# Starting the inner layer norm's residual and variances at the end of layer 0, with re-cut norm chunks and a matching redo in the dense fallback

A Trainium2 kernel in raw Bass, reviewed for correctness before it was run.

## The reference

~~~python
import numpy as np
import jax
import jax.numpy as jnp
def _softmax(x, axis=-1):
    return jax.nn.softmax(x, axis=axis)
def _gelu(x):
    return jax.nn.gelu(x, approximate=True)
def _silu(x):
    return jax.nn.silu(x)
def _sigmoid(x):
    return jax.nn.sigmoid(x)
def _layernorm(x, axis=-1, eps=1e-5):
    m = jnp.mean(x, axis=axis, keepdims=True)
    v = jnp.var(x, axis=axis, keepdims=True)
    return (x - m) / jnp.sqrt(v + eps)
def _scatter_add(tgt, idx, src, axis=0):
    return tgt.at[idx].add(src)
def _segment_sum(src, seg, n):
    return jax.ops.segment_sum(src, seg, n)
kernel_name = 'mk_adj_resnorm_d2_adj_128_1c81bb'
def setup_inputs(seed: int = 0):
    np.random.seed(seed)
    _w = jnp.asarray
    def _rec_inputs():
        import jax
        import jax.numpy as jnp
        _gk = jax.random.key(seed)
        x = -0.003407 + 1.001 * jax.random.normal(jax.random.fold_in(_gk, 1), (2708, 128), jnp.float32)
        _a = jax.random.bernoulli(jax.random.fold_in(_gk, 2), 0.0014771, (2708, 2708))
        _a = jnp.logical_or(_a, jnp.swapaxes(_a, -1, -2))
        _a = jnp.logical_or(_a, jnp.eye(2708, dtype=bool))
        _af = _a.astype(jnp.float32)
        _af = _af * jax.random.uniform(jax.random.fold_in(_gk, 3), (2708, 2708), jnp.float32, 0.05, 1)
        adj = _af
        return x, adj
    x, adj = _rec_inputs()
    def _L0_gnn_setup():
        import jax, jax.numpy as jnp
        import numpy as np
        LN_EPS = 1e-05
        key = jax.random.key(seed)
        ks = jax.random.split(key, 6)
        N, D = (1024, 128)
        return {'node_feats': jax.random.normal(ks[0], (N, D), dtype=jnp.float32), 'adj': jax.random.uniform(ks[1], (N, N), dtype=jnp.float32), 'msg_w': jax.random.normal(ks[2], (D, 2 * D), dtype=jnp.float32) * 0.05, 'msg_b': jax.random.normal(ks[3], (D,), dtype=jnp.float32) * 0.05, 'upd_w': jax.random.normal(ks[4], (D, 2 * D), dtype=jnp.float32) * 0.05, 'upd_b': jax.random.normal(ks[5], (D,), dtype=jnp.float32) * 0.05, 'ln_w': jnp.ones((D,), dtype=jnp.float32), 'ln_b': jnp.zeros((D,), dtype=jnp.float32)}
    _L0_gnn_all = _L0_gnn_setup()
    _L0_gnn_in = {k: v for k, v in _L0_gnn_all.items() if k in ('msg_w', 'msg_b', 'upd_w', 'upd_b', 'ln_w', 'ln_b', )}
    del _L0_gnn_all
    def _L1_gnn_setup():
        import jax, jax.numpy as jnp
        import numpy as np
        N, IN, H, C = (4096, 128, 4, 32)
        HC = H * C
        EDGE_P = 0.008
        def _linear_params(key, fan_in, fan_out, bias=True):
            k1, k2 = jax.random.split(key)
            lim = 1.0 / np.sqrt(fan_in)
            W = jax.random.uniform(k1, (fan_in, fan_out), jnp.float32, -lim, lim)
            if not bias:
                return W
            b = jax.random.uniform(k2, (fan_out,), jnp.float32, -lim, lim)
            return (W, b)
        def _transformer_conv(x, adj, Wq, bq, Wk, bk, Wv, bv, Ws, bs, Wb):
            n = x.shape[0]
            q = (x @ Wq + bq).reshape(n, H, C)
            k = (x @ Wk + bk).reshape(n, H, C)
            v = (x @ Wv + bv).reshape(n, H, C)
            attn = jnp.einsum('nhc,mhc->hnm', q, k) / np.float32(np.sqrt(C))
            mask = adj == 0.0
            neg = jnp.where(mask[None], -jnp.inf, attn)
            m = jnp.max(neg, axis=-1, keepdims=True)
            all_inf = jnp.isneginf(m)
            e = jnp.where(mask[None], 0.0, jnp.exp(neg - jnp.where(all_inf, 0.0, m)))
            denom = jnp.sum(e, axis=-1, keepdims=True)
            alpha = e / jnp.where(denom == 0.0, 1.0, denom)
            out = jnp.einsum('hnm,mhc->hnc', alpha, v)
            out = jnp.transpose(out, (1, 2, 0)).reshape(n, C * H)
            x_r = x @ Ws + bs
            beta = jax.nn.sigmoid(jnp.concatenate([out, x_r, out - x_r], axis=-1) @ Wb)
            return beta * x_r + (1.0 - beta) * out
        key = jax.random.key(seed)
        ks = jax.random.split(key, 7)
        x = jax.random.normal(ks[0], (N, IN), jnp.float32)
        adj = (jax.random.uniform(ks[1], (N, N)) < EDGE_P).astype(jnp.float32)
        Wq, bq = _linear_params(ks[2], IN, HC)
        Wk, bk = _linear_params(ks[3], IN, HC)
        Wv, bv = _linear_params(ks[4], IN, HC)
        Ws, bs = _linear_params(ks[5], IN, HC)
        Wb = _linear_params(ks[6], 3 * HC, 1, bias=False)
        return dict(x=x, adj=adj, Wq=Wq, bq=bq, Wk=Wk, bk=bk, Wv=Wv, bv=bv, Ws=Ws, bs=bs, Wb=Wb)
    _L1_gnn_all = _L1_gnn_setup()
    _L1_gnn_in = {k: v for k, v in _L1_gnn_all.items() if k in ('Wq', 'bq', 'Wk', 'bk', 'Wv', 'bv', 'Ws', 'bs', 'Wb', )}
    del _L1_gnn_all
    return {
        "x": x,
        "adj": adj,
        "L0_gnn_msg_w": _L0_gnn_in["msg_w"],
        "L0_gnn_msg_b": _L0_gnn_in["msg_b"],
        "L0_gnn_upd_w": _L0_gnn_in["upd_w"],
        "L0_gnn_upd_b": _L0_gnn_in["upd_b"],
        "L0_gnn_ln_w": _L0_gnn_in["ln_w"],
        "L0_gnn_ln_b": _L0_gnn_in["ln_b"],
        "L1_gnn_Wq": _L1_gnn_in["Wq"],
        "L1_gnn_bq": _L1_gnn_in["bq"],
        "L1_gnn_Wk": _L1_gnn_in["Wk"],
        "L1_gnn_bk": _L1_gnn_in["bk"],
        "L1_gnn_Wv": _L1_gnn_in["Wv"],
        "L1_gnn_bv": _L1_gnn_in["bv"],
        "L1_gnn_Ws": _L1_gnn_in["Ws"],
        "L1_gnn_bs": _L1_gnn_in["bs"],
        "L1_gnn_Wb": _L1_gnn_in["Wb"],
    }
def reference(x, adj, L0_gnn_msg_w, L0_gnn_msg_b, L0_gnn_upd_w, L0_gnn_upd_b, L0_gnn_ln_w, L0_gnn_ln_b, L1_gnn_Wq, L1_gnn_bq, L1_gnn_Wk, L1_gnn_bk, L1_gnn_Wv, L1_gnn_bv, L1_gnn_Ws, L1_gnn_bs, L1_gnn_Wb):
    import jax
    import jax.numpy as jnp
    def _L0_gnn_ref(node_feats, adj, msg_w, msg_b, upd_w, upd_b, ln_w, ln_b):
        import jax, jax.numpy as jnp
        import numpy as np
        LN_EPS = 1e-05
        D = node_feats.shape[-1]
        s = node_feats @ msg_w[:, :D].T
        d = node_feats @ msg_w[:, D:].T
        messages = jax.nn.gelu(s[:, None, :] + d[None, :, :] + msg_b, approximate=False)
        aggregated = jnp.einsum('ijd,ij->id', messages, adj)
        combined = jnp.concatenate([node_feats, aggregated], axis=-1)
        new_feats = combined @ upd_w.T + upd_b
        h = jax.nn.gelu(new_feats, approximate=False) + node_feats
        mu = jnp.mean(h, axis=-1, keepdims=True)
        var = jnp.var(h, axis=-1, keepdims=True)
        return (h - mu) / jnp.sqrt(var + LN_EPS) * ln_w + ln_b
    def _L1_gnn_ref(x, adj, Wq, bq, Wk, bk, Wv, bv, Ws, bs, Wb):
        import jax, jax.numpy as jnp
        import numpy as np
        N, IN, H, C = (4096, 128, 4, 32)
        HC = H * C
        EDGE_P = 0.008
        def _linear_params(key, fan_in, fan_out, bias=True):
            k1, k2 = jax.random.split(key)
            lim = 1.0 / np.sqrt(fan_in)
            W = jax.random.uniform(k1, (fan_in, fan_out), jnp.float32, -lim, lim)
            if not bias:
                return W
            b = jax.random.uniform(k2, (fan_out,), jnp.float32, -lim, lim)
            return (W, b)
        def _transformer_conv(x, adj, Wq, bq, Wk, bk, Wv, bv, Ws, bs, Wb):
            n = x.shape[0]
            q = (x @ Wq + bq).reshape(n, H, C)
            k = (x @ Wk + bk).reshape(n, H, C)
            v = (x @ Wv + bv).reshape(n, H, C)
            attn = jnp.einsum('nhc,mhc->hnm', q, k) / np.float32(np.sqrt(C))
            mask = adj == 0.0
            neg = jnp.where(mask[None], -jnp.inf, attn)
            m = jnp.max(neg, axis=-1, keepdims=True)
            all_inf = jnp.isneginf(m)
            e = jnp.where(mask[None], 0.0, jnp.exp(neg - jnp.where(all_inf, 0.0, m)))
            denom = jnp.sum(e, axis=-1, keepdims=True)
            alpha = e / jnp.where(denom == 0.0, 1.0, denom)
            out = jnp.einsum('hnm,mhc->hnc', alpha, v)
            out = jnp.transpose(out, (1, 2, 0)).reshape(n, C * H)
            x_r = x @ Ws + bs
            beta = jax.nn.sigmoid(jnp.concatenate([out, x_r, out - x_r], axis=-1) @ Wb)
            return beta * x_r + (1.0 - beta) * out
        return _transformer_conv(x, adj, Wq, bq, Wk, bk, Wv, bv, Ws, bs, Wb)
    x = _layernorm(x + _L0_gnn_ref(x, adj, L0_gnn_msg_w, L0_gnn_msg_b, L0_gnn_upd_w, L0_gnn_upd_b, L0_gnn_ln_w, L0_gnn_ln_b), axis=-1)
    x = _layernorm(x + _L1_gnn_ref(x, adj, L1_gnn_Wq, L1_gnn_bq, L1_gnn_Wk, L1_gnn_bk, L1_gnn_Wv, L1_gnn_bv, L1_gnn_Ws, L1_gnn_bs, L1_gnn_Wb), axis=-1)
    return x
_drawn_inputs = setup_inputs
def setup_inputs(seed=0):
    import zlib
    import numpy as np
    out = dict(_drawn_inputs(seed))
    spreads = {'L0_gnn_ln_w': (1.0, 0.2), 'L0_gnn_ln_b': (0.0, 0.1)}
    factors = {'L0_gnn_upd_b': 2.907, 'L1_gnn_bq': 8.0, 'L1_gnn_bk': 8.0}
    for name, (base, spread) in spreads.items():
        noise = np.random.default_rng([zlib.crc32(name.encode()), seed]).standard_normal(out[name].shape)
        drawn = base * np.exp(spread * noise) if base else spread * noise
        out[name] = jnp.asarray(drawn.astype(out[name].dtype))
    for name, factor in factors.items():
        out[name] = (out[name] * factor).astype(out[name].dtype)
    return out
~~~

## The kernel before

This version passed the check below.

Parts that the change does not touch are left out, as marked.

~~~python
import concourse.bass as bass
from concourse import mybir
from contextlib import ExitStack
ALU = mybir.AluOpType
ACT = mybir.ActivationFunctionType
F32 = mybir.dt.float32
BF16 = mybir.dt.bfloat16
I32 = mybir.dt.int32
U32 = mybir.dt.uint32
AX = mybir.AxisListType
N = 2708
D = 128
H, HC = 4, 32
R = 124
T = -(-N // R)
RL = N - (T - 1) * R
PAIRS = T // 2
BW = 2 * R
NB = -(-N // BW)
CAND = 8 * NB
SLOTS = 24
G = 10
E = G * 128
WIDE = 128
PAY = 3
GAP = 256 - BW
EPS = 1e-5
SCALE = float(HC) ** -0.5
NEG = -1.0e30
assert T % 2 == 0 and R < 128 and BW <= 256 and NB + 1 <= 15
class Count:
    def __init__(self, eng, sem, passed=None):
        self.eng, self.sem, self.passed, self.n, self.base = eng, sem, passed, 0, 0
    def did(self, instruction):
# ... lines 35 to 37 left out
    def at(self, mark):
        self.eng.wait_ge(self.sem, self.base + mark)
    def last(self):
        self.at(self.n)
# ... lines 42 to 44 left out
def outcome(v, order, numerators, denominators, att_read, reads, wg, zx, skip, b, z_ready):
# ... lines 46 to 49 left out
    v.tensor_tensor(b.att[:].rearrange("p (c h) -> p h c", h=H), numerators.rearrange("p (h c) -> p h c", c=HC),
                    b.rden[:].unsqueeze(2).to_broadcast([R, H, HC]), ALU.mult).then_inc(att_read, 1)
    order.eng.wait_ge(att_read, reads)
    m = order.did(v.tensor_tensor_reduce(out=b.tmp[:], in0=b.att[:], in1=wg[:, 0, :], scale=1.0, scalar=0.0,
                                         op0=ALU.mult, op1=ALU.add, accum_out=b.z1[:]))
    order.at(m)
    v.tensor_tensor(b.z2[:], b.z1[:], zx, ALU.add).then_inc(z_ready, 1)
    order.did(v.tensor_tensor(b.diff[:], skip, b.att[:], ALU.subtract))
def mix(v, order, x1, result, b):
# ... lines 59 to 61 left out
    order.at(m)
    m = order.did(v.scalar_tensor_tensor(out=b.tmp[:], in0=b.diff[:], scalar=b.beta[:, 0:1], in1=b.att[:],
                                         op0=ALU.mult, op1=ALU.add))
    order.at(m)
    return order.did(v.tensor_tensor(result, b.tmp[:], x1, ALU.add))
class Gate:
    def __init__(self, sb, ctx, name):
        def rows(part, width):
            return sb(f"{part}_{name}", [R, width], ctx=ctx)
        self.den, self.rden = rows("den", H), rows("rden", H)
        self.att, self.tmp, self.diff = rows("att", D), rows("tmp", D), rows("diff", D)
        self.z1, self.z2, self.ez, self.beta = rows("z1", 1), rows("z2", 1), rows("ez", 1), rows("beta", 1)
NORM_CHUNKS = 4
TILES_OF = [(n * T // NORM_CHUNKS, (n + 1) * T // NORM_CHUNKS) for n in range(NORM_CHUNKS)]
class Norm:
    def __init__(self, sb, sem, ctx, name):
        def rows(part):
            return sb(f"{part}_{name}", [R, T], ctx=ctx)
        self.halves = sb(f"halves_{name}", [R, T, 6], ctx=ctx)
        self.mean2, self.gap, self.square, self.var = rows("mean2"), rows("gap"), rows("square"), rows("var")
        self.std, self.rstd, self.shift = rows("std"), rows("rstd"), rows("shift")
        self.halves_ready = sem(f"halves_ready_{name}", ctx)
        self.var_ready = sem(f"var_ready_{name}", ctx)
        self.std_ready = sem(f"std_ready_{name}", ctx)
        self.shift_ready = sem(f"shift_ready_{name}", ctx)
def norm_variances(v, order, h, kept, n):
    lo, hi = TILES_OF[n]
    for t in range(lo, hi):
        v.bn_stats(kept.halves[:, t, :], h[:, t, :]).then_inc(kept.halves_ready, 1)
    order.eng.wait_ge(kept.halves_ready, hi)
    part = kept.halves[:, lo:hi, :]
    m = order.did(v.tensor_tensor(kept.gap[:, lo:hi], part[:, :, 1], part[:, :, 4], ALU.subtract))
    order.did(v.tensor_tensor(kept.mean2[:, lo:hi], part[:, :, 1], part[:, :, 4], ALU.add))
    order.did(v.tensor_tensor(kept.var[:, lo:hi], part[:, :, 2], part[:, :, 5], ALU.add))
    order.at(m)
    m = order.did(v.tensor_tensor(kept.square[:, lo:hi], kept.gap[:, lo:hi], kept.gap[:, lo:hi], ALU.mult))
    order.at(m)
    v.scalar_tensor_tensor(out=kept.var[:, lo:hi], in0=kept.square[:, lo:hi], scalar=D / 4.0,
                           in1=kept.var[:, lo:hi], op0=ALU.mult, op1=ALU.add).then_inc(kept.var_ready, 1)
def norm_deviations(a, act, kept, eps, n):
    lo, hi = TILES_OF[n]
    act.wait_ge(kept.var_ready, n + 1)
    a.activation(kept.std[:, lo:hi], kept.var[:, lo:hi], ACT.Sqrt, scale=1.0 / D, bias=eps[:, 0:1]).then_inc(
        kept.std_ready, 1)
def norm_shifts(v, order, kept, n):
    lo, hi = TILES_OF[n]
    order.eng.wait_ge(kept.std_ready, n + 1)
    m = order.did(v.reciprocal(kept.rstd[:, lo:hi], kept.std[:, lo:hi]))
    order.at(m)
    v.scalar_tensor_tensor(out=kept.shift[:, lo:hi], in0=kept.mean2[:, lo:hi], scalar=-0.5, in1=kept.rstd[:, lo:hi],
                           op0=ALU.mult, op1=ALU.mult).then_inc(kept.shift_ready, 1)
def norm_rows(a, act, h, kept, n, normed):
    act.wait_ge(kept.shift_ready, n + 1)
    for t in range(*TILES_OF[n]):
        a.activation(h[:, t, :], h[:, t, :], ACT.Identity, scale=kept.rstd[:, t:t + 1],
                     bias=kept.shift[:, t:t + 1]).then_inc(normed, 1)
def dense_layer0(nc, sb, sem, ps, adj, adj_row, d_table, s_all, u_all, updT, ident, gl_all):
    with ExitStack() as c:
        dT = sb("dense_dT", [D, T * R], ctx=c)
        sT = sb("dense_sT", [D, T * R], ctx=c)
        aggT = sb("dense_aggT", [D, T * R], ctx=c)
        d_in = sb("dense_d_in", [R, D], ctx=c)
        s_in = sb("dense_s_in", [R, D], ctx=c)
        msg = [sb(f"dense_msg{s}", [D, N], ctx=c) for s in range(2)]
        agg = [sb(f"dense_agg{s}", [D, 1], ctx=c) for s in range(2)]
        agg_tile = sb("dense_agg_tile", [D, R], ctx=c)
        cleared = sem("dense_cleared", c)
        d_loaded = sem("dense_d_loaded", c)
        s_copied = sem("dense_s_copied", c)
        turned = sem("dense_turned", c)
        kept = sem("dense_kept", c)
        row_in = [sem(f"dense_row_in{s}", c) for s in range(2)]
        msg_made = sem("dense_msg_made", c)
        agg_made = sem("dense_agg_made", c)
        agg_kept = sem("dense_agg_kept", c)
        tile_copied = sem("dense_tile_copied", c)
        summed = sem("dense_summed", c)
        done = sem("dense_done", c)
        with nc.Block() as block:
            @block.gpsimd
            def _(pool):
                nc.gpsimd.memset(d_in[:], 0.0).then_inc(cleared, 1)
                nc.gpsimd.memset(aggT[:], 0.0).then_inc(cleared, 1)
            @block.sync
            def _(sp):
                sp.wait_ge(cleared, 2)
                sp.dma_start(d_in[:], d_table[0:R, :]).then_inc(d_loaded, 16)
                with sp.Fori(1, T - 1) as t:
                    sp.wait_ge(turned, t)
                    sp.dma_start(d_in[:], d_table[bass.ds(t * R, R), :]).then_inc(d_loaded, 16)
                sp.wait_ge(turned, T - 1)
                sp.dma_start(d_in[0:RL, :], d_table[(T - 1) * R:N, :]).then_inc(d_loaded, 16)
                for s in range(2):
                    sp.dma_start(adj_row[s][:], adj[s:s + 1, :].to_broadcast([D, N])).then_inc(row_in[s], 16)
                with sp.Fori(1, N // 2) as i:
                    for s in range(2):
                        sp.wait_ge(agg_made, 2 * i + s - 1)
                        sp.dma_start(adj_row[s][:], adj[bass.ds(2 * i + s, 1), :].to_broadcast([D, N])).then_inc(
                            row_in[s], 16)
            @block.tensor
            def _(pe):
                pe.wait_ge(d_loaded, 16)
                pe.wait_ge(s_copied, 1)
                nc.tensor.transpose(ps[0][:, 0:R], d_in[:], ident[0:R, 0:R])
                nc.tensor.transpose(ps[0][:, R:2 * R], s_in[:], ident[0:R, 0:R]).then_inc(turned, 1)
                with pe.Fori(1, T) as t:
                    pe.wait_ge(d_loaded, 16 * t + 16)
                    pe.wait_ge(s_copied, t + 1)
                    pe.wait_ge(kept, 2 * t)
                    nc.tensor.transpose(ps[0][:, 0:R], d_in[:], ident[0:R, 0:R])
                    nc.tensor.transpose(ps[0][:, R:2 * R], s_in[:], ident[0:R, 0:R]).then_inc(turned, 1)
                with pe.Fori(0, T) as t:
                    pe.wait_ge(tile_copied, t + 1)
                    nc.tensor.matmul(ps[1][0:R, 0:D], ident[0:R, 0:R], u_all[:, t, :], start=True, stop=False)
                    nc.tensor.matmul(ps[1][0:R, 0:D], agg_tile[:], updT[:], start=False, stop=True).then_inc(summed, 1)
            @block.scalar
            def _(act):
                with act.Fori(0, T) as t:
                    act.wait_ge(turned, t + 1)
                    nc.scalar.copy(dT[:, bass.ds(t * R, R)], ps[0][:, 0:R]).then_inc(kept, 1)
                    nc.scalar.copy(sT[:, bass.ds(t * R, R)], ps[0][:, R:2 * R]).then_inc(kept, 1)
                act.wait_ge(kept, 2 * T)
                def message(n, s):
                    nc.scalar.activation(msg[s][:], dT[:, 0:N], ACT.Gelu, bias=sT[:, bass.ds(n, 1)]).then_inc(
# ... lines 186 to 192 left out
                with act.Fori(0, T) as t:
                    act.wait_ge(summed, t + 1)
                    nc.scalar.activation(gl_all[:, t, :], ps[1][0:R, 0:D], ACT.Gelu).then_inc(done, 1)
                act.wait_ge(done, T)
            @block.vector
            def _(dve):
                v = nc.vector
                v.tensor_copy(s_in[:], s_all[:, 0, :]).then_inc(s_copied, 1)
                with dve.Fori(1, T) as t:
                    dve.wait_ge(turned, t)
                    v.tensor_copy(s_in[:], s_all[:, t, :]).then_inc(s_copied, 1)
                dve.wait_ge(cleared, 2)
                with dve.Fori(0, N // 2) as i:
                    for s in range(2):
                        dve.wait_ge(row_in[s], 16 * i + 16)
                        dve.wait_ge(msg_made, 2 * i + s + 1)
                        v.tensor_tensor_reduce(out=msg[s][:], in0=msg[s][:], in1=adj_row[s][:], scale=1.0,
                                               scalar=0.0, op0=ALU.mult, op1=ALU.add,
                                               accum_out=agg[s][:]).then_inc(agg_made, 1)
                        dve.wait_ge(agg_made, 2 * i + s + 1)
                        v.tensor_copy(aggT[:, bass.ds(2 * i + s, 1)], agg[s][:]).then_inc(agg_kept, 1)
                dve.wait_ge(agg_kept, N)
                v.tensor_copy(agg_tile[:], aggT[:, 0:R]).then_inc(tile_copied, 1)
                with dve.Fori(1, T) as t:
                    dve.wait_ge(done, t)
                    v.tensor_copy(agg_tile[:], aggT[:, bass.ds(t * R, R)]).then_inc(tile_copied, 1)
def dense_layer1(nc, sb, sem, ps, adj, kv_table, qx_all, zx_all, wg, x_all, ident, gl_all):
    COLS = [(a, min(N, a + 512)) for a in range(0, N, 512)]
    with ExitStack() as c:
        kT = sb("dense_kT", [D, T * R], ctx=c)
        V = sb("dense_V", [R, T, D], ctx=c)
        k_in = sb("dense_k_in", [R, D], ctx=c)
        q_in = sb("dense_q_in", [R, D], ctx=c)
        qT = sb("dense_qT", [D, R], ctx=c)
        qh = sb("dense_qh", [D, R], ctx=c)
        of_head = sb("dense_of_head", [D, H], ctx=c)
        adj_t = sb("dense_adj_t", [R, N], ctx=c)
        past = sb("dense_past", [R, N], ctx=c)
        e = sb("dense_e", [R, T * R], ctx=c)
# ... lines 232 to 263 left out
        with nc.Block() as block:
# ... lines 265 to 280 left out
            def _(sp):
# ... lines 282 to 290 left out
                sp.dma_start(k_in[0:RL, :], kv_table[(T - 1) * R:N, 0:D]).then_inc(k_loaded, 16)
                sp.dma_start(adj_t[:], adj[0:R, :]).then_inc(adj_loaded, 16)
                with sp.Fori(1, T - 1) as t:
                    sp.wait_ge(tile_done, t)
                    sp.dma_start(adj_t[:], adj[bass.ds(t * R, R), :]).then_inc(adj_loaded, 16)
                sp.wait_ge(tile_done, T - 1)
                sp.dma_start(adj_t[0:RL, :], adj[(T - 1) * R:N, :]).then_inc(adj_loaded, 16)
                sp.wait_ge(v_loaded, 32)
            @block.tensor
            def _(pe):
                def turn_k(t):
                    pe.wait_ge(k_loaded, 16 * t + 16)
                    nc.tensor.transpose(ps[0][:, 0:R], k_in[:], ident[0:R, 0:R]).then_inc(k_turned, 1)
                turn_k(0)
                with pe.Fori(1, T) as t:
# ... lines 306 to 344 left out
            def _(dve):
# ... lines 346 to 348 left out
                PER_HEAD, PER_TILE = 3, 9
                with dve.Fori(0, T) as t:
# ... lines 351 to 354 left out
                    with dve.Fori(0, H) as h:
# ... lines 356 to 359 left out
                        order.at(m)
                        dve.wait_ge(scored, done)
                        for n, (a, b) in enumerate(COLS):
                            v.scalar_tensor_tensor(out=e[:, a:b], in0=ps[n][0:R, 0:b - a], scalar=SCALE,
                                                   in1=past[:, a:b], op0=ALU.mult, op1=ALU.add).then_inc(scores_read, 1)
                        in_head = t * (PER_TILE + H * PER_HEAD) + h * PER_HEAD
                        dve.wait_ge(scores_read, done * len(COLS))
                        v.tensor_reduce(top[:], e[:, 0:N], AX.X, ALU.max).then_inc(order_sem, 1)
                        dve.wait_ge(order_sem, in_head + 2)
                        v.tensor_scalar(below[:], top[:], -1.0, None, ALU.mult).then_inc(below_ready, 1)
                        dve.wait_ge(exp_done, done)
                        v.scalar_tensor_tensor(out=e[:, 0:N], in0=adj_t[:], scalar=0.0, in1=e[:, 0:N],
                                               op0=ALU.not_equal, op1=ALU.mult, accum_out=total[:]).then_inc(order_sem, 1)
# ... lines 373 to 375 left out
                        with dve.Fori(1, T) as j:
                            dve.wait_ge(attended, (done - 1) * T + j)
                            v.tensor_copy(e_in[:], e[:, bass.ds(j * R, R)]).then_inc(e_copied, 1)
                        dve.wait_ge(attended, done * T)
                        v.tensor_copy(num[:, bass.ds(h, 1), :].rearrange("p a c -> p (a c)"),
                                      ps[7][0:R, 0:HC]).then_inc(head_done, 1)
# ... lines 382 to 392 left out
def adj_resnorm_kernel(nc, x, adj, msg_w, msg_b, upd_w, upd_b, ln_w, ln_b,
                       Wq, bq, Wk, bk, Wv, bv, Ws, bs, Wb, out, debug=None):
    with ExitStack() as whole:
        def sb(name, shape, dt=F32, ctx=whole):
            return ctx.enter_context(nc.sbuf_tensor(name, shape, dt))
        def sem(name, ctx=whole):
            return ctx.enter_context(nc.semaphore(name))
        d_table = nc.dram_tensor("d_table", (N, D), F32, kind="Internal").ap()
        kv_table = nc.dram_tensor("kv_table", (N, 2 * D), F32, kind="Internal").ap()
# ... lines 402 to 411 left out
        x_all = sb("x_all", [R, T, D])
        MT_all = sb("MT_all", [R, T, E], BF16)
        J_all = sb("J_all", [128, T, G], I32)
        RS_all = sb("RS_all", [128, T, G], I32)
        deg_all = sb("deg_all", [R, T])
        bad = sb("bad", [R, 1])
        gl_all = sb("gl_all", [R, T, D])
        w1 = sb("w1", [D, 4, D])
        b1 = sb("b1", [R, 4, D])
        wb = sb("wb", [R, 3, D])
        ln = sb("ln", [R, 2, D])
        eps = sb("eps", [R, 1])
        flag = sb("flag", [1, 1], I32)
        late_in = sem("late_in")
        ps = [whole.enter_context(nc.psum_tensor(f"ps{n}", [128, 512], F32)) for n in range(8)]
        STORES = ((0, 8, 8), (8, 16, 16), (16, T - 1, T))
        mid = ExitStack()
        whole.enter_context(mid)
        s_all = sb("s_all", [R, T, D], ctx=mid)
        u_all = sb("u_all", [R, T, D], ctx=mid)
        updT = sb("updT", [D, D], ctx=mid)
        d_all = sb("d_all", [R, T, D], ctx=mid)
        d_stored = sem("d_stored", mid)
        adj_t = [sb(f"adj{s}", [D, N], ctx=mid) for s in range(2)]
        adj_loaded = [sem(f"adj_loaded{s}", mid) for s in range(2)]
        with ExitStack() as p0:
# ... lines 438 to 455 left out
            MADE, ZEROED = 14, 5
            with nc.Block() as block:
                @block.gpsimd
                def _(pool):
# ... lines 460 to 484 left out
                    def place(t, s):
                        g.tensor_copy(xin[s][:], x_all[:, t, :]).then_inc(x_in, 1)
                    pool.wait_ge(x_first, 16)
                    for s in range(2):
# ... lines 489 to 495 left out
                def _(sp):
                    sp.dma_start(w_in[:, 0:2, :], msg_w.rearrange("o (h d) -> o h d", h=2)).then_inc(weights_in, 16)
                    sp.dma_start(w_in[:, 2:4, :], upd_w.rearrange("o (h d) -> o h d", h=2)).then_inc(weights_in, 16)
                    x_rows = x[0:(T - 1) * R, :].rearrange("(t p) d -> p t d", p=R)
                    sp.dma_start(x_all[:, 0:2, :], x_rows[:, 0:2, :]).then_inc(x_first, 16)
                    sp.dma_start(bias0[:, 1, :], msg_b[None, :].to_broadcast([128, D])).then_inc(weights_in, 16)
                    sp.dma_start(bias0[:, 2, :], upd_b[None, :].to_broadcast([128, D])).then_inc(weights_in, 16)
                    sp.dma_start(x_all[:, 2:T - 1, :], x_rows[:, 2:, :]).then_inc(x_rest, 16)
                    sp.wait_ge(const_made, ZEROED)
                    sp.dma_start(x_all[0:RL, T - 1, :], x[(T - 1) * R:N, :]).then_inc(x_rest, 16)
                    for s in range(2):
                        sp.dma_start(adj_t[s][0:R, :], adj[s * R:(s + 1) * R, :]).then_inc(adj_loaded[s], 16)
                    for n, w in enumerate((Wk, Wv, Wq, Ws)):
                        sp.dma_start(w1[:, n, :], w).then_inc(late_in, 16)
                    for n, b in enumerate((bk, bv, bq, bs)):
                        sp.dma_start(b1[:, n, :], b[None, :].to_broadcast([R, D])).then_inc(late_in, 16)
                    for n, b in enumerate((ln_w, ln_b)):
                        sp.dma_start(ln[:, n, :], b[None, :].to_broadcast([R, D])).then_inc(late_in, 16)
                    sp.dma_start(wb[:].rearrange("p a d -> p (a d)"),
                                 Wb.rearrange("d a -> a d").to_broadcast([R, 3 * D])).then_inc(late_in, 16)
# ... lines 516 to 588 left out
        with ExitStack() as p1:
# ... lines 590 to 613 left out
            J = [sb(f"J{s}", [128, G], I32, ctx=p1) for s in range(2)]
            RS = [sb(f"RS{s}", [128, G], I32, ctx=p1) for s in range(2)]
# ... lines 616 to 618 left out
            M = [sb(f"M{s}", [128, G, 128], BF16, ctx=p1) for s in range(2)]
            Mw = [sb(f"Mw{s}", [128, G, 128], ctx=p1) for s in range(2)]
            MT = [sb(f"MT{s}", [R, E], ctx=p1) for s in range(2)]
# ... lines 622 to 652 left out
            CHUNKS = [(0, 4), (4, 8), (8, G)]
            with nc.Block() as block:
# ... lines 655 to 698 left out
                def _(dve):
# ... lines 700 to 785 left out
                    def edges(t, s, first):
# ... lines 787 to 795 left out
                        order.at(m)
                        v.tensor_scalar(J[s][:], node[:], float(BW), None, ALU.subtract).then_inc(index_ready, 1)
                        order.at(m_rs)
                        m = order.did(v.tensor_scalar(row_i[:], RS[s][:], 127, None, ALU.bitwise_and))
# ... lines 800 to 821 left out
                    step(2, 0, 1, first=True)
                    step(3, 1, 1)
                    start = order.n
                    per_pair = start - a
                    with dve.Fori(2, PAIRS) as i:
                        order.base = dve.snap(i * per_pair - 2 * per_pair + start)
                        order.n = 0
                        for s in range(2):
                            step(2 * i + s, s, i)
                        assert order.n == per_pair
                    order.base, order.n = 0, start + (PAIRS - 2) * per_pair
                    step(T, 0, PAIRS, now=False)
                @block.tensor
                def _(pe):
                    mm, tr = nc.tensor.matmul, nc.tensor.transpose
                    def pack(t):
                        pe.wait_ge(slots_ready, t + 1)
                        for k in range(SLOTS):
                            m = mm(ps_pack, lane_hot[:, SLOTS - k:SLOTS - k + 128],
                                   rhs[:, k * G * PAY:k * G * PAY + WIDE],
                                   start=(k == 0), stop=(k == SLOTS - 1))
                        m.then_inc(packed, 1)
                    def turn(t, s, first):
                        pe.wait_ge(hot_ready, t + 1)
                        if not first:
# ... lines 847 to 853 left out
                    def messages(t, s, i, first):
# ... lines 855 to 865 left out
                        if not first:
                            pe.wait_ge(gl_ready, t)
                        for c, (a, b) in enumerate(CHUNKS):
                            pe.wait_ge(msg_ready, 3 * t + c + 1)
# ... lines 870 to 872 left out
                    def update(t, first):
                        pe.wait_ge(aggT_ready, t + 1)
                        mm(ps_upd, ident[0:R, 0:R], u_all[:, t, :], start=True, stop=False)
                        mm(ps_upd, aggT[:], updT[:], start=False, stop=True).then_inc(upd_ready, 1)
                    def step(t, s, i, now=True, prev=True, prev2=True, first1=False, first2=False):
                        if prev:
# ... lines 879 to 896 left out
                def _(act):
                    a = nc.scalar
                    def gelus(t, s, first):
                        for c, (lo, hi) in enumerate(CHUNKS):
# ... lines 901 to 903 left out
                            a.activation(msg[:, lo:hi, :].rearrange("p g d -> p (g d)"),
                                         ps_msg[c][:, 0:(hi - lo) * D], ACT.Gelu).then_inc(msg_ready, 1)
                        act.wait_ge(agg_ready, t + 1)
                        if not first:
                            act.wait_ge(upd_ready, t)
                        a.copy(aggT[:], ps_agg).then_inc(aggT_ready, 1)
                        act.wait_ge(upd_ready, t + 1)
                        a.activation(gl_all[:, t, :], ps_upd, ACT.Gelu).then_inc(gl_ready, 1)
                    def take_turned(t, s, first):
                        act.wait_ge(hot_turned, t + 1)
                        if not first:
                            act.wait_ge(sums_ready, 3 * t - 3)
                        for n, (lo, hi) in enumerate(((0, 1024), (1024, E))):
                            a.copy(MT[s][:, lo:hi], ps_turn[n][0:R, 0:hi - lo]).then_inc(MT_ready, 1)
                            a.copy(MT_all[:, t, lo:hi], ps_turn[n][0:R, 0:hi - lo]).then_inc(MT_ready, 1)
                    def count(t, s, i, first):
                        act.wait_ge(adj_loaded[s], 16 * i + 16)
                        if not first:
                            act.wait_ge(act_order, 2 * t)
                            act.wait_ge(slots_ready, t - 1)
                        a.activation(sgn[:], adj_t[s][0:R, :], ACT.Sign).then_inc(act_order, 1)
                        act.wait_ge(act_order, 2 * t + 1)
                        a.activation(sgn[:], sgn[:], ACT.Square, accum_out=nz[s][:]).then_inc(adj_counted, 1)
# ... lines 927 to 943 left out
                    step(T + 1, 1, PAIRS, now=False, prev=False)
                    act.wait_ge(gl_ready, T)
        with ExitStack() as pf:
            bad_turned = sem("bad_turned", pf)
            flag_ready = sem("flag_ready", pf)
            with nc.Block() as block:
                @block.tensor
                def _(pe):
                    nc.tensor.transpose(ps[0][0:1, 0:R], bad[:], ident[0:R, 0:R]).then_inc(bad_turned, 1)
                @block.vector
                def _(dve):
                    dve.wait_ge(bad_turned, 1)
                    nc.vector.tensor_reduce(flag[:], ps[0][0:1, 0:R], AX.X, ALU.max).then_inc(flag_ready, 1)
                    dve.wait_ge(flag_ready, 1)
        with nc.If(nc.values_load(flag[0:1, 0:1], min_val=0, max_val=1)):
            dense_layer0(nc, sb, sem, ps, adj, adj_t, d_table, s_all, u_all, updT, ident, gl_all)
        mid.close()
        qx_all = sb("qx_all", [R, T, 2, D])
        zx_all = sb("zx_all", [R, T])
        wg = sb("wg", [R, 2, D])
        with ExitStack() as pm:
            norm0, norm1 = Norm(sb, sem, pm, "inner"), Norm(sb, sem, pm, "outer")
            x1 = [sb(f"x1_{s}", [R, D], ctx=pm) for s in range(2)]
            x1T = [sb(f"x1T{s}", [D, R], ctx=pm) for s in range(2)]
            kv_all = sb("kv_all", [R, T, 2 * D], ctx=pm)
            z = [sb(f"zx{s}", [R, 1], ctx=pm) for s in range(2)]
            z_terms = [sb(f"z_terms{s}", [R, D], ctx=pm) for s in range(2)]
            z_bias = sb("z_bias", [R, 1], ctx=pm)
            m_order = sem("m_order", pm)
            normed = sem("normed", pm)
            h_ready = sem("h_ready", pm)
            xb_ready = sem("xb_ready", pm)
            scaled = sem("scaled", pm)
            x1_ready = sem("x1_ready", pm)
            x1_turned = sem("x1_turned", pm)
            x1T_ready = sem("x1T_ready", pm)
            x1_kept = sem("x1_kept", pm)
            proj1 = sem("proj1", pm)
            kv_ready = sem("kv_ready", pm)
            qx_ready = sem("qx_ready", pm)
            z_kept = sem("z_kept", pm)
            z_ready = sem("z_ready", pm)
            kv_stored = sem("kv_stored", pm)
            with nc.Block() as block:
                @block.vector
                def _(dve):
                    v = nc.vector
                    order = Count(dve, m_order)
                    order.did(v.tensor_tensor(wg[:, 0, :], wb[:, 0, :], wb[:, 2, :], ALU.add))
                    m = order.did(v.tensor_tensor(wg[:, 1, :], wb[:, 1, :], wb[:, 2, :], ALU.subtract))
                    order.at(m)
                    order.did(v.tensor_tensor_reduce(out=z_terms[0][:], in0=b1[:, 3, :], in1=wg[:, 1, :], scale=1.0,
                                                     scalar=0.0, op0=ALU.mult, op1=ALU.add, accum_out=z_bias[:]))
                    def residual(n):
                        a, b = TILES_OF[n]
                        v.tensor_tensor(gl_all[:, a:b, :], gl_all[:, a:b, :], x_all[:, a:b, :], ALU.add).then_inc(
                            h_ready, 1)
                        dve.wait_ge(h_ready, n + 1)
                        norm_variances(v, order, gl_all, norm0, n)
                    def add_x(n):
                        a, b = TILES_OF[n]
                        part = gl_all[:, a:b, :]
                        dve.wait_ge(scaled, n + 1)
                        dve.wait_ge(xb_ready, n + 1)
                        m = order.did(v.tensor_tensor(part, part, x_all[:, a:b, :], ALU.add))
                        order.at(m)
                        norm_variances(v, order, gl_all, norm1, n)
                    for n in range(NORM_CHUNKS + 3):
                        if n < NORM_CHUNKS:
                            residual(n)
                        if 1 <= n <= NORM_CHUNKS:
                            norm_shifts(v, order, norm0, n - 1)
                        if 2 <= n <= NORM_CHUNKS + 1:
                            add_x(n - 2)
                        if n >= 3:
                            norm_shifts(v, order, norm1, n - 3)
                    order.last()
                    def add_bias(t, s, first):
                        dve.wait_ge(proj1, t + 1)
                        v.tensor_tensor(kv_all[:, t, :], ps[2 + s][0:R, 0:2 * D],
                                        b1[:, 0:2, :].rearrange("p a d -> p (a d)"), ALU.add).then_inc(kv_ready, 1)
                        if not first:
                            dve.wait_ge(z_kept, t - 1)
# ... lines 1027 to 1029 left out
                        v.tensor_tensor(qx_all[:, t, :, :].rearrange("p a d -> p (a d)"), ps[2 + s][0:R, 2 * D:4 * D],
                                        b1[:, 2:4, :].rearrange("p a d -> p (a d)"), ALU.add).then_inc(qx_ready, 1)
                        dve.wait_ge(z_ready, t + 1)
                        v.tensor_tensor(zx_all[:, bass.ds(t, 1)], z[s][:], z_bias[:], ALU.add).then_inc(z_kept, 1)
                    for s in range(2):
                        add_bias(s, s, True)
# ... lines 1036 to 1040 left out
                def _(act):
# ... lines 1042 to 1049 left out
                    def norm(t, s, first):
# ... lines 1051 to 1053 left out
                        a_.activation(x1[s][:], gl_all[:, t, :], ACT.Identity, scale=norm1.rstd[:, bass.ds(t, 1)],
                                      bias=norm1.shift[:, bass.ds(t, 1)]).then_inc(x1_ready, 1)
                    def take(t, s, first):
                        act.wait_ge(x1_turned, t + 1)
                        if not first:
                            act.wait_ge(proj1, t - 1)
                        a_.copy(x1T[s][:], ps[s][:, 0:R]).then_inc(x1T_ready, 1)
                    act.wait_ge(norm1.shift_ready, NORM_CHUNKS)
                    norm(0, 0, True)
                    norm(1, 1, True)
# ... lines 1064 to 1075 left out
                def _(pe):
                    def turn(t, s, first):
                        pe.wait_ge(x1_ready, t + 1)
                        if not first:
                            pe.wait_ge(x1T_ready, t - 1)
                        nc.tensor.transpose(ps[s][:, 0:R], x1[s][:], ident[0:R, 0:R]).then_inc(x1_turned, 1)
                    def project(t, s, first):
                        pe.wait_ge(x1T_ready, t + 1)
# ... lines 1084 to 1093 left out
                        turn(2 * i + 1, 1, False)
                        project(2 * i, 0, False)
                        turn(2 * i + 2, 0, False)
                        project(2 * i + 1, 1, False)
                    turn(T - 1, 1, False)
                    project(T - 2, 0, False)
                    project(T - 1, 1, False)
                @block.gpsimd
                def _(pool):
                    g = nc.gpsimd
                    def add_ln_b(n):
                        a, b = TILES_OF[n]
                        pool.wait_ge(h_ready, n + 1)
                        g.tensor_tensor(x_all[:, a:b, :], x_all[:, a:b, :], ln[:, 1:2, :].to_broadcast([R, b - a, D]),
                                        ALU.add).then_inc(xb_ready, 1)
                    def times_ln_w(n):
                        a, b = TILES_OF[n]
                        pool.wait_ge(normed, b)
                        g.tensor_tensor(gl_all[:, a:b, :], gl_all[:, a:b, :],
                                        ln[:, 0:1, :].to_broadcast([R, b - a, D]), ALU.mult).then_inc(scaled, 1)
                    for n in range(NORM_CHUNKS + 1):
                        if n < NORM_CHUNKS:
                            add_ln_b(n)
                        if n >= 1:
                            times_ln_w(n - 1)
                    pool.wait_ge(norm1.var_ready, NORM_CHUNKS)
                    with pool.Fori(0, PAIRS) as i:
                        for s in range(2):
                            pool.wait_ge(x1_ready, 2 * i + s + 1)
                            g.tensor_copy(x_all[:, 2 * i + s, :], x1[s][:]).then_inc(x1_kept, 1)
                    pool.wait_ge(x1_kept, T)
                @block.sync
                def _(sp):
# ... lines 1127 to 1130 left out
                    sp.dma_start(kv_table[(T - 1) * R:N, :], kv_all[0:RL, T - 1, :]).then_inc(kv_stored, 16)
                    sp.wait_ge(kv_stored, 16 * (len(STORES) + 1))
        with ExitStack() as p2:
            J2 = [sb(f"J2_{s}", [128, G], I32, ctx=p2) for s in range(2)]
            MTf = [sb(f"MTf{s}", [R, E], ctx=p2) for s in range(2)]
            KV = [sb(f"KV{s}", [128, G, 2 * D], ctx=p2) for s in range(2)]
            V = [sb(f"V{s}", [128, G, D], ctx=p2) for s in range(2)]
# ... lines 1138 to 1148 left out
            PV = sb("PV", [128, G, D + H], ctx=p2)
# ... lines 1150 to 1441 left out
_INS = ['x', 'adj', 'L0_gnn_msg_w', 'L0_gnn_msg_b', 'L0_gnn_upd_w', 'L0_gnn_upd_b', 'L0_gnn_ln_w', 'L0_gnn_ln_b',
        'L1_gnn_Wq', 'L1_gnn_bq', 'L1_gnn_Wk', 'L1_gnn_bk', 'L1_gnn_Wv', 'L1_gnn_bv', 'L1_gnn_Ws', 'L1_gnn_bs',
        'L1_gnn_Wb']
def kernel(**inputs):
# ... lines 1446 to 1451 left out
    for name in _INS:
        a = _np.ascontiguousarray(inputs[name])
        arrays[f"in_{name}_dram"] = a
        args.append(nc.dram_tensor(f"in_{name}_dram", a.shape, _mybir.dt.from_np(a.dtype), kind="ExternalInput").ap())
    args.append(nc.dram_tensor("out_0_dram", (N, D), _mybir.dt.from_np(_np.dtype("float32")),
# ... lines 1457 to 1461 left out
~~~

## The change

The change moves the residual add and the variance statistics of the first three norm chunks out of the middle phase. They now run at the tail of the layer 0 phase, where VectorE has finished its edge work while TensorE and ScalarE still process the last tiles. The chunks are re-cut so that only the last three tiles remain for the middle phase, and the inner norm's buffers and semaphores live for the whole kernel. When the dense fallback runs and overwrites `gl_all`, it repeats the early chunks into the same buffers under its own set of semaphores.

~~~diff
--- before.py
+++ after.py
@@ -70,17 +70,23 @@
             return sb(f"{part}_{name}", [R, width], ctx=ctx)
         self.den, self.rden = rows("den", H), rows("rden", H)
         self.att, self.tmp, self.diff = rows("att", D), rows("tmp", D), rows("diff", D)
         self.z1, self.z2, self.ez, self.beta = rows("z1", 1), rows("z2", 1), rows("ez", 1), rows("beta", 1)
-NORM_CHUNKS = 4
-TILES_OF = [(n * T // NORM_CHUNKS, (n + 1) * T // NORM_CHUNKS) for n in range(NORM_CHUNKS)]
+EARLY = 3
+TILES_OF = [(n * (T - 3) // EARLY, (n + 1) * (T - 3) // EARLY) for n in range(EARLY)] + [(T - 3, T)]
+NORM_CHUNKS = len(TILES_OF)
 class Norm:
-    def __init__(self, sb, sem, ctx, name):
+    def __init__(self, sb, sem, ctx, name, like=None):
         def rows(part):
             return sb(f"{part}_{name}", [R, T], ctx=ctx)
-        self.halves = sb(f"halves_{name}", [R, T, 6], ctx=ctx)
-        self.mean2, self.gap, self.square, self.var = rows("mean2"), rows("gap"), rows("square"), rows("var")
-        self.std, self.rstd, self.shift = rows("std"), rows("rstd"), rows("shift")
+        if like is None:
+            self.halves = sb(f"halves_{name}", [R, T, 6], ctx=ctx)
+            self.mean2, self.gap, self.square, self.var = rows("mean2"), rows("gap"), rows("square"), rows("var")
+            self.std, self.rstd, self.shift = rows("std"), rows("rstd"), rows("shift")
+        else:
+            self.halves, self.mean2, self.gap, self.square = like.halves, like.mean2, like.gap, like.square
+            self.var, self.std, self.rstd, self.shift = like.var, like.std, like.rstd, like.shift
+        self.h_ready = sem(f"h_ready_{name}", ctx)
         self.halves_ready = sem(f"halves_ready_{name}", ctx)
         self.var_ready = sem(f"var_ready_{name}", ctx)
         self.std_ready = sem(f"std_ready_{name}", ctx)
         self.shift_ready = sem(f"shift_ready_{name}", ctx)
@@ -97,8 +103,13 @@
     m = order.did(v.tensor_tensor(kept.square[:, lo:hi], kept.gap[:, lo:hi], kept.gap[:, lo:hi], ALU.mult))
     order.at(m)
     v.scalar_tensor_tensor(out=kept.var[:, lo:hi], in0=kept.square[:, lo:hi], scalar=D / 4.0,
                            in1=kept.var[:, lo:hi], op0=ALU.mult, op1=ALU.add).then_inc(kept.var_ready, 1)
+def residual(v, order, h, x, kept, n):
+    lo, hi = TILES_OF[n]
+    v.tensor_tensor(h[:, lo:hi, :], h[:, lo:hi, :], x[:, lo:hi, :], ALU.add).then_inc(kept.h_ready, 1)
+    order.eng.wait_ge(kept.h_ready, n + 1)
+    norm_variances(v, order, h, kept, n)
 def norm_deviations(a, act, kept, eps, n):
     lo, hi = TILES_OF[n]
     act.wait_ge(kept.var_ready, n + 1)
     a.activation(kept.std[:, lo:hi], kept.var[:, lo:hi], ACT.Sqrt, scale=1.0 / D, bias=eps[:, 0:1]).then_inc(
@@ -114,9 +125,9 @@
     act.wait_ge(kept.shift_ready, n + 1)
     for t in range(*TILES_OF[n]):
         a.activation(h[:, t, :], h[:, t, :], ACT.Identity, scale=kept.rstd[:, t:t + 1],
                      bias=kept.shift[:, t:t + 1]).then_inc(normed, 1)
-def dense_layer0(nc, sb, sem, ps, adj, adj_row, d_table, s_all, u_all, updT, ident, gl_all):
+def dense_layer0(nc, sb, sem, ps, adj, adj_row, d_table, s_all, u_all, updT, ident, gl_all, x_all, norm0):
     with ExitStack() as c:
         dT = sb("dense_dT", [D, T * R], ctx=c)
         sT = sb("dense_sT", [D, T * R], ctx=c)
         aggT = sb("dense_aggT", [D, T * R], ctx=c)
@@ -136,8 +147,10 @@
         agg_kept = sem("dense_agg_kept", c)
         tile_copied = sem("dense_tile_copied", c)
         summed = sem("dense_summed", c)
         done = sem("dense_done", c)
+        again = Norm(sb, sem, c, "again", like=norm0)
+        again_order = sem("again_order", c)
         with nc.Block() as block:
             @block.gpsimd
             def _(pool):
                 nc.gpsimd.memset(d_in[:], 0.0).then_inc(cleared, 1)
@@ -215,8 +228,12 @@
                 v.tensor_copy(agg_tile[:], aggT[:, 0:R]).then_inc(tile_copied, 1)
                 with dve.Fori(1, T) as t:
                     dve.wait_ge(done, t)
                     v.tensor_copy(agg_tile[:], aggT[:, bass.ds(t * R, R)]).then_inc(tile_copied, 1)
+                order = Count(dve, again_order)
+                for n in range(EARLY):
+                    dve.wait_ge(done, TILES_OF[n][1])
+                    residual(v, order, gl_all, x_all, again, n)
 def dense_layer1(nc, sb, sem, ps, adj, kv_table, qx_all, zx_all, wg, x_all, ident, gl_all):
     COLS = [(a, min(N, a + 512)) for a in range(0, N, 512)]
     with ExitStack() as c:
         kT = sb("dense_kT", [D, T * R], ctx=c)
@@ -420,8 +437,9 @@
         b1 = sb("b1", [R, 4, D])
         wb = sb("wb", [R, 3, D])
         ln = sb("ln", [R, 2, D])
         eps = sb("eps", [R, 1])
+        norm0 = Norm(sb, sem, whole, "inner")
         flag = sb("flag", [1, 1], I32)
         late_in = sem("late_in")
         ps = [whole.enter_context(nc.psum_tensor(f"ps{n}", [128, 512], F32)) for n in range(8)]
         STORES = ((0, 8, 8), (8, 16, 16), (16, T - 1, T))
@@ -830,8 +848,11 @@
                             step(2 * i + s, s, i)
                         assert order.n == per_pair
                     order.base, order.n = 0, start + (PAIRS - 2) * per_pair
                     step(T, 0, PAIRS, now=False)
+                    for n in range(EARLY):
+                        dve.wait_ge(gl_ready, TILES_OF[n][1])
+                        residual(v, order, gl_all, x_all, norm0, n)
                 @block.tensor
                 def _(pe):
                     mm, tr = nc.tensor.matmul, nc.tensor.transpose
                     def pack(t):
@@ -955,24 +976,23 @@
                     dve.wait_ge(bad_turned, 1)
                     nc.vector.tensor_reduce(flag[:], ps[0][0:1, 0:R], AX.X, ALU.max).then_inc(flag_ready, 1)
                     dve.wait_ge(flag_ready, 1)
         with nc.If(nc.values_load(flag[0:1, 0:1], min_val=0, max_val=1)):
-            dense_layer0(nc, sb, sem, ps, adj, adj_t, d_table, s_all, u_all, updT, ident, gl_all)
+            dense_layer0(nc, sb, sem, ps, adj, adj_t, d_table, s_all, u_all, updT, ident, gl_all, x_all, norm0)
         mid.close()
         qx_all = sb("qx_all", [R, T, 2, D])
         zx_all = sb("zx_all", [R, T])
         wg = sb("wg", [R, 2, D])
         with ExitStack() as pm:
-            norm0, norm1 = Norm(sb, sem, pm, "inner"), Norm(sb, sem, pm, "outer")
+            norm1 = Norm(sb, sem, pm, "outer")
             x1 = [sb(f"x1_{s}", [R, D], ctx=pm) for s in range(2)]
             x1T = [sb(f"x1T{s}", [D, R], ctx=pm) for s in range(2)]
             kv_all = sb("kv_all", [R, T, 2 * D], ctx=pm)
             z = [sb(f"zx{s}", [R, 1], ctx=pm) for s in range(2)]
             z_terms = [sb(f"z_terms{s}", [R, D], ctx=pm) for s in range(2)]
             z_bias = sb("z_bias", [R, 1], ctx=pm)
             m_order = sem("m_order", pm)
             normed = sem("normed", pm)
-            h_ready = sem("h_ready", pm)
             xb_ready = sem("xb_ready", pm)
             scaled = sem("scaled", pm)
             x1_ready = sem("x1_ready", pm)
             x1_turned = sem("x1_turned", pm)
@@ -993,25 +1013,18 @@
                     m = order.did(v.tensor_tensor(wg[:, 1, :], wb[:, 1, :], wb[:, 2, :], ALU.subtract))
                     order.at(m)
                     order.did(v.tensor_tensor_reduce(out=z_terms[0][:], in0=b1[:, 3, :], in1=wg[:, 1, :], scale=1.0,
                                                      scalar=0.0, op0=ALU.mult, op1=ALU.add, accum_out=z_bias[:]))
-                    def residual(n):
-                        a, b = TILES_OF[n]
-                        v.tensor_tensor(gl_all[:, a:b, :], gl_all[:, a:b, :], x_all[:, a:b, :], ALU.add).then_inc(
-                            h_ready, 1)
-                        dve.wait_ge(h_ready, n + 1)
-                        norm_variances(v, order, gl_all, norm0, n)
                     def add_x(n):
                         a, b = TILES_OF[n]
                         part = gl_all[:, a:b, :]
                         dve.wait_ge(scaled, n + 1)
                         dve.wait_ge(xb_ready, n + 1)
                         m = order.did(v.tensor_tensor(part, part, x_all[:, a:b, :], ALU.add))
                         order.at(m)
                         norm_variances(v, order, gl_all, norm1, n)
-                    for n in range(NORM_CHUNKS + 3):
-                        if n < NORM_CHUNKS:
-                            residual(n)
+                    residual(v, order, gl_all, x_all, norm0, NORM_CHUNKS - 1)
+                    for n in range(1, NORM_CHUNKS + 3):
                         if 1 <= n <= NORM_CHUNKS:
                             norm_shifts(v, order, norm0, n - 1)
                         if 2 <= n <= NORM_CHUNKS + 1:
                             add_x(n - 2)
@@ -1102,9 +1115,9 @@
                 def _(pool):
                     g = nc.gpsimd
                     def add_ln_b(n):
                         a, b = TILES_OF[n]
-                        pool.wait_ge(h_ready, n + 1)
+                        pool.wait_ge(norm0.h_ready, n + 1)
                         g.tensor_tensor(x_all[:, a:b, :], x_all[:, a:b, :], ln[:, 1:2, :].to_broadcast([R, b - a, D]),
                                         ALU.add).then_inc(xb_ready, 1)
                     def times_ln_w(n):
                         a, b = TILES_OF[n]
~~~

## The check

The check is the build for the chip, then a run in the instruction-level simulator with its race detector on. The run must end, and the outputs must be finite and agree with the reference within bounds. The ways it can end:

A. it passes
B. a data race: two accesses to the same memory (SBUF, PSUM or DRAM) that nothing orders, a PSUM bank conflict among them
C. a semaphore race: a wait that different increments can meet, or an increment or clear that is not ordered with a wait and can change what the wait sees
D. deadlock or hang: instructions wait on each other for ever, whether the build finds the cycle, the simulator stops, or the run times out
E. NaN or inf turns up in an output or on the way
F. wrong values: finite, but they differ from the reference by more than the check allows
G. a read of memory that was never written or still holds another tile's data, or an access out of bounds
H. the build refuses the kernel: no space, an operand or instruction that the hardware rules do not allow, or a check of the builder such as low-precision accumulation
I. the chip stops the program with an error

## The review, before the run

Sizes: T = 22, so `TILES_OF` is (0,6), (6,12), (12,19), (19,22). `NORM_CHUNKS` stays 4, and the chunks cover every tile once.

**`gl_all` in the layer 0 phase.** ScalarE writes tile t and then does `.then_inc(gl_ready, 1)`. VectorE waits with `dve.wait_ge(gl_ready, TILES_OF[n][1])`, that is 6, 12 and 19, then adds in place. ScalarE may still be writing tiles 19 to 21, which are disjoint. No visible code in that phase reads `gl_all`. The new work follows `step(T, 0, PAIRS, now=False)`, VectorE's last step, so nothing waits on it and no cycle arises.

**`order` in that phase.** After the loop, base is 0 and n is `start + (PAIRS - 2) * per_pair`, then `step(T)` adds its own marks. The marks in `norm_variances` are therefore absolute. Waiting on the `square` mark also covers `mean2`, `gap` and the first `var` write. The assert on `per_pair` sits before the new code.

**norm0 semaphores across blocks.**
- `h_ready`: 3 increments, then 1 in the middle phase, where the wait is 4.
- `halves_ready`: 6 + 6 + 7 = 19, then 3; the middle wait is `hi` = 22.
- `var_ready`: 3 + 1; ScalarE waits for 1 to 4.
- They sit in `whole`, so no scope exit releases them between the phases.

**End of the layer 0 block.** VectorE's last `var` write is not waited for there. Its reader, `norm_deviations`, waits on `var_ready`, which that write increments, and the buffer is not reused. `norm_shifts` reads `mean2` only after `std_ready`, which follows `var_ready`. For the last chunk, ScalarE still ends with `act.wait_ge(gl_ready, T)` before the block boundary, as before.

**`x_all`.** GpSimd adds `ln_b` after `norm0.h_ready` reaches n + 1, when the residual has already read that chunk. For chunk 3 the wait of 4 needs the middle-phase residual, which VectorE issues before any wait on GpSimd.

**Middle-phase order.** VectorE runs residual(3), then n = 1 to 6: inner shifts 0 to 3, `add_x` 0 to 3, outer shifts 0 to 3. Apart from residual(3), which now comes first, this is the old sequence without the early residuals. GpSimd needs `normed` at 6, 12, 19 and 22, which the rows supply.

**Dense branch.** ScalarE rewrites `gl_all` from PSUM, so the earlier residual is discarded, not added twice. `again` redoes chunks 0 to 2 after `done` reaches 6, 12 and 19. Chunk 3 is added once, later. This is the weakest logic: the final `again.var_ready` increment is never waited on, and ScalarE's later wait on `norm0.var_ready` is already met. The block boundary orders that last `var` write with its reader. The branch needs an overflow flag. Degrees average about 9 against 24 slots, and a tile averages about 1116 edges against 1280, so these inputs should not take it.

**Space.** norm0 adds 528 + 7 × 88 = 1144 bytes per partition to every phase. The visible `whole` tensors take about 87 KB, `mid` 56 KB and the dense buffers 56 KB, so about 201 KB with norm0. The Trainium skill's SBUF page gives about 208 KiB usable. The layer 0 phase may be comparably full, and much of its allocation is not shown; this place deserves the least trust for the executed path.

**Allocation order and names.** norm0 is allocated before `mid`, so `mid.close()` does not disturb it. The old local `residual` and `h_ready` are replaced at every visible use.

**Numerics and uninitialised reads.** The arithmetic is unchanged. Every column of `halves`, `var` and `mean2` is written before it is read. All operands start at partition 0.

Chances: A 83%, B 4%, C 3%, D 2%, E 1%, F 1%, G 1%, H 5%, I 0%.

Forecast: A.

## The result

The version passed the check.

## Which parts matter

Each of these was run through the same check:

- the change without its part at lines 965 to 974 (from `norm0, norm1 = Norm(sb, sem, pm, "inner"), Norm(sb, sem, pm, "outer")`) of the kernel before: was refused by the build ("ValueError: Tensor name 'halves_inner' already used (TensorDebugInfo(tensor_name='halves_inner', format='NHC', shape=VecI64([124, 22, 6]))) /   line 1472, in kernel: adj_resnorm_kernel(nc, *args) /   line 986, in adj_resnorm_kernel: norm0, norm1 = Norm(sb, sem, pm, "inner"), Norm(sb, sem, pm, "outer")")

## Why

The version passed the build, the run and the race detector. T is 22, so `TILES_OF` is (0,6), (6,12), (12,19), (19,22) and `NORM_CHUNKS` is still 4. Chunks 0 to 2 now start in the layer 0 phase, and chunk 3 stays in the middle phase.

**The early read of `gl_all`.** ScalarE writes tile t with a GELU that ends in `.then_inc(gl_ready, 1)`. VectorE runs `dve.wait_ge(gl_ready, TILES_OF[n][1])` before the in-place add, so it waits for 6, 12 and 19 finished tiles. The tiles that ScalarE may still be writing lie outside the chunk. Waiting on the lower bound `TILES_OF[n][0]` would not by itself have covered the chunk's tiles (not run).

**No cycle.** The early residuals stand after `step(T, 0, PAIRS, now=False)`, VectorE's last step in that block. ScalarE's final `act.wait_ge(gl_ready, T)` needs nothing from them.

**Semaphores that span two phases.** Each count continues where the first phase left it.
- `h_ready` gets 3 increments, then 1. `residual` for chunk 3 waits for 4.
- `halves_ready` gets 19, then 3. The wait is `hi`, which is 22.
- `var_ready` gets 3, then 1. ScalarE waits for 1 to 4.

This works because `norm0 = Norm(sb, sem, whole, "inner")` keeps buffers and semaphores for the whole kernel. `pm` opens only after layer 0, so a norm held there would not exist when the early residuals run.

**The marks in the layer 0 block.** The new calls come after `assert order.n == per_pair` and after `order.base` is set back to 0, so their marks are absolute. Inside the `Fori` body they would have changed the count per pair (not run).

**`x_all`.** GpSimd adds `ln_b` to a chunk in place, after `pool.wait_ge(norm0.h_ready, n + 1)`. The residual's own add raises that semaphore, so `x_all` has been read by then.

**The dense branch.** It writes `gl_all` anew from PSUM, so nothing is added twice. `Norm(sb, sem, c, "again", like=norm0)` shares the buffers but makes new semaphores. With norm0's own semaphores, which already stand at 3 chunks, the waits on `h_ready` and `halves_ready` in `residual` and `norm_variances` would be met at once and order nothing (not run). VectorE waits for `again.h_ready` itself, so `x_all` is read before VectorE leaves the branch. The last `var` write there has no wait inside the block. Its later reader waits on `norm0.var_ready`, which is already met, so that wait does not order the two; the block boundary does.

**The run with a part left out.** Keeping the old line `norm0, norm1 = Norm(sb, sem, pm, "inner"), Norm(sb, sem, pm, "outer")` was refused with "Tensor name 'halves_inner' already used". The early allocation therefore needs the late one removed. That run stopped at the build and says nothing of the data flow.

**Space.** norm0 now takes 1144 bytes per partition in every phase, where before it took them in the middle phase alone. The build accepted it.

**Not settled.** No run shows whether the dense branch was taken. The code that sets `bad` is not among the printed lines, and the average degree only makes the branch unlikely. The pass therefore confirms the path that these inputs took, most likely the ordinary one, while the redo in the branch rests on reading.

## On a chip

The VectorE page of the Trainium skill says that on trn2 a same-engine read after write with no semaphore can return stale data; the code guards the dependent steps of `residual` and `norm_variances` with waits, so nothing shown points to a chip failure of that kind; the last `var` write of the dense branch still rests on the block boundary. Whether the early residuals really overlap the last tiles and save time is open, and for that nothing is shown.

## The review in hindsight

The forecast was right. The deciding steps were the re-cut bounds set against `dve.wait_ge(gl_ready, TILES_OF[n][1])`, and the counts carried across two blocks: 3 + 1, 19 + 3, 3 + 1.

The line "They sit in `whole`, so no scope exit releases them between the phases" named the condition on which those counts rest. "Allocation order and names" did not mention what the partial run later showed: a second "inner" norm is refused by its tensor name.

The 5% on H fits the doubt about space, which the build then accepted.

The review named two weak places, the dense branch as "the weakest logic" and space as the one that "deserves the least trust for the executed path". Its `x_all` paragraph left out the redo: there GpSimd's wait on `norm0.h_ready` is already met for chunks 0 to 2, and what helps is VectorE's own wait on `again.h_ready` before it leaves the branch, together with the block boundary.

## What to carry to other kernels

When work moves from one phase to an earlier one, recount every semaphore it raises over both phases, and check that its buffers and semaphores are allocated before the first use and live to the last. Remove the old allocation in the same change: the run that kept it was refused for a tensor name already in use. If a fallback repeats the moved work, check that its waits are not already met by the first pass, check what orders the later readers and writers whose waits the first pass has already met, and remember that a passing run says little about a branch it may not have taken.
